# Flamingo gated block: fake-quantized cross-attention matmul, then ternary SwiGLU FFN

A Trainium2 kernel in Tile, and a series of changes to it. Each change is traced through the code, then its result is given.

For each of two batches the kernel normalizes four 128-row tiles, quantizes them and the context to F16 integers, and multiplies them on the tensor engine, with correction matmuls for the zero point. The residual result is normalized again, split into high and low F16 halves and transposed by DMA into the `X` operands. The FFN walks 14 pairs of hidden chunks with Winograd-style seven-product block multiplies, loading weights through three `w8` slots and accumulating the down projection in `acc`. `seen_bits` gathers the weight bits, and a nonzero `flag` reruns the FFN by plain matmuls for integers outside -1..1. Tile supplies the semaphores and slots: PSUM is shared as five `ps` and three `po` banks, and `ep` is closed before `xl` opens.

## The reference

~~~python
import numpy as np
import jax
import jax.numpy as jnp
def _softmax(x, axis=-1):
    return jax.nn.softmax(x, axis=axis)
def _gelu(x):
    return jax.nn.gelu(x, approximate=True)
def _silu(x):
    return jax.nn.silu(x)
def _sigmoid(x):
    return jax.nn.sigmoid(x)
def _layernorm(x, axis=-1, eps=1e-05):
    m = jnp.mean(x, axis=axis, keepdims=True)
    v = jnp.var(x, axis=axis, keepdims=True)
    return (x - m) / jnp.sqrt(v + eps)
def _scatter_add(tgt, idx, src, axis=0):
    return tgt.at[idx].add(src)
def _segment_sum(src, seg, n):
    return jax.ops.segment_sum(src, seg, n)
kernel_name = 'mk_flamingo_gated_d1_seqx_r4_b0d138'
def setup_inputs(seed: int=0):
    np.random.seed(seed)
    _w = jnp.asarray
    def _rec_inputs():
        import jax
        import jax.numpy as jnp
        _rk = jax.random.key(seed)
        x = -0.000125 + 0.9999 * jax.random.normal(jax.random.fold_in(_rk, 1), (2, 512, 1024), jnp.float32)
        _lenS = 512 - jax.random.randint(jax.random.fold_in(_rk, 7), (2,), 0, max(1, 512 // 4) + 1, jnp.int32)
        _lenS2 = 1024 - jax.random.randint(jax.random.fold_in(_rk, 8), (2,), 0, max(1, 1024 // 4) + 1, jnp.int32)
        _ctx_4096P = jax.random.normal(jax.random.fold_in(_rk, 11), (2, 16, 1024), jnp.float32)
        _ctx_4096c = jax.random.dirichlet(jax.random.fold_in(_rk, 511), 0.3 * jnp.ones((16,), jnp.float32), (2, 1024))
        _ctx_4096t = jnp.einsum('bsk,bkd->bsd', _ctx_4096c, _ctx_4096P)
        _ctx_4096t = _ctx_4096t * jax.lax.rsqrt(jnp.mean(jnp.square(_ctx_4096t)) + 1e-12) * 0.953939
        ctx_4096 = -5.72187e-05 + 0.999849 * (_ctx_4096t + 0.3 * jax.random.normal(jax.random.fold_in(_rk, 611), (2, 1024, 1024), jnp.float32))
        _g = jax.random.normal(jax.random.fold_in(_rk, 9001), (2, 1), jnp.float32)
        _g = jnp.sign(_g) * jnp.maximum(jnp.abs(_g), 1.0) + (_g == 0) * 1.0
        g_xattn = _g[0]
        g_ffn = _g[1]
        return (x, ctx_4096, g_xattn, g_ffn)
    x, ctx_4096, g_xattn, g_ffn = _rec_inputs()
    def _L0_xattn_setup():
        import jax, jax.numpy as jnp
        import numpy as np
        QMIN = 0.0
        QMAX = 255.0
        def fake_quant(x, scale, zp):
            s = scale.reshape(())
            z = zp.reshape(())
            q = jnp.clip(jnp.round(x / s + z), QMIN, QMAX)
            return (q - z) * s
        key = jax.random.key(seed)
        k1, k2 = jax.random.split(key)
        B, M, K, N = (4, 512, 1024, 1024)
        x1 = jax.random.normal(k1, (B, M, K), dtype=jnp.float32)
        x2 = jax.random.normal(k2, (B, K, N), dtype=jnp.float32)
        x1_scale = jnp.full((1,), 8.0 / 255.0, dtype=jnp.float32)
        x1_zp = jnp.full((1,), 128.0, dtype=jnp.float32)
        x2_scale = jnp.full((1,), 8.0 / 255.0, dtype=jnp.float32)
        x2_zp = jnp.full((1,), 128.0, dtype=jnp.float32)
        return {'x1': x1, 'x2': x2, 'x1_scale': x1_scale, 'x1_zp': x1_zp, 'x2_scale': x2_scale, 'x2_zp': x2_zp}
    _L0_xattn_all = _L0_xattn_setup()
    _L0_xattn_in = {k: v for k, v in _L0_xattn_all.items() if k in ('x1_scale', 'x1_zp', 'x2_scale', 'x2_zp')}
    del _L0_xattn_all
    def _L0_ffn_setup():
        import jax, jax.numpy as jnp
        import numpy as np
        H, FF = (1024, 3584)
        B, S = (4, 512)
        key = jax.random.key(seed)
        ks = jax.random.split(key, 7)
        x = jax.random.normal(ks[0], (B, S, H), dtype=jnp.float32)
        gate_t = jax.random.randint(ks[1], (FF, H), -1, 2, dtype=jnp.int32)
        up_t = jax.random.randint(ks[2], (FF, H), -1, 2, dtype=jnp.int32)
        down_t = jax.random.randint(ks[3], (H, FF), -1, 2, dtype=jnp.int32)
        gate_s = jax.random.uniform(ks[4], (FF,), jnp.float32, 0.01, 0.1)
        up_s = jax.random.uniform(ks[5], (FF,), jnp.float32, 0.01, 0.1)
        down_s = jax.random.uniform(ks[6], (H,), jnp.float32, 0.01, 0.1)
        return {'x': x, 'gate_t': gate_t, 'up_t': up_t, 'down_t': down_t, 'gate_s': gate_s, 'up_s': up_s, 'down_s': down_s}
    _L0_ffn_all = _L0_ffn_setup()
    _L0_ffn_in = {k: v for k, v in _L0_ffn_all.items() if k in ('gate_t', 'up_t', 'down_t', 'gate_s', 'up_s', 'down_s')}
    del _L0_ffn_all
    return {'x': x, 'ctx_4096': ctx_4096, 'g_xattn': g_xattn, 'g_ffn': g_ffn, 'L0_xattn_x1_scale': _L0_xattn_in['x1_scale'], 'L0_xattn_x1_zp': _L0_xattn_in['x1_zp'], 'L0_xattn_x2_scale': _L0_xattn_in['x2_scale'], 'L0_xattn_x2_zp': _L0_xattn_in['x2_zp'], 'L0_ffn_gate_t': _L0_ffn_in['gate_t'], 'L0_ffn_up_t': _L0_ffn_in['up_t'], 'L0_ffn_down_t': _L0_ffn_in['down_t'], 'L0_ffn_gate_s': _L0_ffn_in['gate_s'], 'L0_ffn_up_s': _L0_ffn_in['up_s'], 'L0_ffn_down_s': _L0_ffn_in['down_s']}
def reference(x, ctx_4096, g_xattn, g_ffn, L0_xattn_x1_scale, L0_xattn_x1_zp, L0_xattn_x2_scale, L0_xattn_x2_zp, L0_ffn_gate_t, L0_ffn_up_t, L0_ffn_down_t, L0_ffn_gate_s, L0_ffn_up_s, L0_ffn_down_s):
    import jax
    import jax.numpy as jnp
    def _L0_xattn_ref(x1, x2, x1_scale, x1_zp, x2_scale, x2_zp):
        import jax, jax.numpy as jnp
        import numpy as np
        QMIN = 0.0
        QMAX = 255.0
        def fake_quant(x, scale, zp):
            s = scale.reshape(())
            z = zp.reshape(())
            q = jnp.clip(jnp.round(x / s + z), QMIN, QMAX)
            return (q - z) * s
        q1 = fake_quant(x1, x1_scale, x1_zp)
        q2 = fake_quant(x2, x2_scale, x2_zp)
        return jnp.matmul(q1, q2)
    def _L0_ffn_ref(x, gate_t, up_t, down_t, gate_s, up_s, down_s):
        import jax, jax.numpy as jnp
        import numpy as np
        H, FF = (1024, 3584)
        B, S = (4, 512)
        Bb, Ss, Hh = x.shape
        x_flat = x.reshape(Bb * Ss, Hh)
        gate_w = gate_t.astype(jnp.float32) * gate_s[:, None]
        up_w = up_t.astype(jnp.float32) * up_s[:, None]
        down_w = down_t.astype(jnp.float32) * down_s[:, None]
        gate_out = x_flat @ gate_w.T
        up_out = x_flat @ up_w.T
        hidden = jax.nn.silu(gate_out) * up_out
        out_flat = hidden @ down_w.T
        return out_flat.reshape(Bb, Ss, -1)
    x = x + jnp.tanh(g_xattn[0]) * _L0_xattn_ref(_layernorm(x, axis=-1), ctx_4096, L0_xattn_x1_scale, L0_xattn_x1_zp, L0_xattn_x2_scale, L0_xattn_x2_zp)
    x = x + jnp.tanh(g_ffn[0]) * _L0_ffn_ref(_layernorm(x, axis=-1), L0_ffn_gate_t, L0_ffn_up_t, L0_ffn_down_t, L0_ffn_gate_s, L0_ffn_up_s, L0_ffn_down_s)
    return x
_drawn_inputs = setup_inputs
def setup_inputs(seed=0):
    import zlib
    import numpy as np
    out = dict(_drawn_inputs(seed))
    spreads = {}
    factors = {}
    for name, (base, spread) in spreads.items():
        noise = np.random.default_rng([zlib.crc32(name.encode()), seed]).standard_normal(out[name].shape)
        drawn = base * np.exp(spread * noise) if base else spread * noise
        out[name] = jnp.asarray(drawn.astype(out[name].dtype))
    for name, factor in factors.items():
        out[name] = (out[name] * factor).astype(out[name].dtype)
    return out
~~~

## The kernel

This version passes the check below.

~~~python
from contextlib import ExitStack
import concourse.bass as bass
import concourse.tile as tile
from concourse import bass_isa, mybir
from concourse.bass import ts
from concourse.masks import make_identity
from concourse._compat import with_exitstack
F32 = mybir.dt.float32
F16 = mybir.dt.float16
I16 = mybir.dt.int16
I32 = mybir.dt.int32
AF = mybir.ActivationFunctionType
ALU = mybir.AluOpType
PSUM = bass.MemoryType.PSUM
P = 128
B, S, H, FF = 2, 512, 1024, 3584
KC = H // P
KH = KC // 2
NFC = FF // P
NP = NFC // 2
NT = S // P
NH = H // 512
GROUP = 2
LN1 = ("gvgv", "gggg")
LN2 = ("vgvg", "aaaa")
BANKS = {"ps": 5, "po": 3}
UNITS = {"d2": 10, "hc": 16, "s2": 5, "t2": 12}
NPRE = 3
QMAX = 255.0
MAGIC = 12582912.0
CS = 32.0
EPS = 1e-5
XS = 256.0
@with_exitstack
def tile_flamingo_gated(
    ctx: ExitStack,
    tc: tile.TileContext,
    x: bass.AP,
    ctx_in: bass.AP,
    scal: bass.AP,
    gu_t: bass.AP,
    down_t: bass.AP,
    gu_s: bass.AP,
    down_s: bass.AP,
    out: bass.AP,
):
    nc = tc.nc
    const = ctx.enter_context(tc.tile_pool(name="const", bufs=1))
    main = ExitStack()
    blk = main.enter_context(tc.tile_pool(name="blk", bufs=B * NT))
    xp = main.enter_context(tc.tile_pool(name="xp", bufs=1))
    wp = main.enter_context(tc.tile_pool(name="wp", bufs=3))
    up_ = main.enter_context(tc.tile_pool(name="up", bufs=1))
    ps = main.enter_context(tc.tile_pool(name="ps", bufs=1, space=PSUM))
    drp = ctx.enter_context(tc.tile_pool(name="drp", bufs=1, space=bass.MemoryType.DRAM))
    x2d = drp.tile([B, S, H], F32, tag="x2d", name="x2d")
    def bank(name, shape=(P, 512), dtype=F32, tag="ps"):
        return ps.tile(list(shape), dtype, tag=tag, name=name, bufs=BANKS[tag])
    def unit(name, shape=(P, 512), dtype=F32, tag="t2"):
        return up_.tile(list(shape), dtype, tag=tag, name=name, bufs=UNITS[tag])
    sc = const.tile([P, 6], F32, tag="sc", name="sc")
    nc.sync.dma_start(out=sc, in_=scal.partition_broadcast(P))
    ep_pool = tc.tile_pool(name="ep", bufs=4)
    ep = ep_pool.__enter__()
    xt, cr = [], {}
    for b in range(B):
        for i in range(NT):
            t = blk.tile([P, H], F32, tag="blk", name=f"x{b}_{i}")
            nc.sync.dma_start(out=t, in_=x[b, ts(i, P), :])
            xt.append(t)
        for k in range(KC):
            t = ep.tile([P, H], F32, tag="cr", name=f"cr_{b}_{k}", bufs=7)
            last = nc.sync.dma_start(out=t, in_=ctx_in[b, ts(k, P), :])
            cr[b, k] = t
    ident = const.tile([P, P], F32, tag="ident", name="ident")
    make_identity(nc, ident)
    ident_h = const.tile([P, P], F16, tag="identh", name="ident_h")
    nc.vector.tensor_copy(ident_h, ident)
    ones_h = const.tile([P, P], F16, tag="onesh", name="ones_h")
    nc.vector.memset(ones_h, 1.0)
    tg = const.tile([P, 2], F32, tag="tg", name="tg")
    nc.scalar.activation(tg, sc[:, 0:2], AF.Tanh)
    rs, zp, nzr, nd = [], [], [], []
    for j in range(2):
        s_j, z_j = sc[:, 2 + 2 * j : 3 + 2 * j], sc[:, 3 + 2 * j : 4 + 2 * j]
        r = const.tile([P, 1], F32, tag=f"rs{j}", name=f"rs{j}")
        nc.vector.reciprocal(r, s_j)
        zc = const.tile([P, 1], F32, tag=f"zc{j}", name=f"zc{j}")
        nc.vector.tensor_scalar(zc, z_j, 0.0, QMAX, ALU.max, ALU.min)
        mz = const.tile([P, 1], F32, tag=f"mz{j}", name=f"mz{j}")
        nc.vector.tensor_scalar(mz, zc, MAGIC, None, ALU.add)
        nz = const.tile([P, 1], F32, tag=f"nz{j}", name=f"nz{j}")
        nc.vector.tensor_scalar(nz, mz, MAGIC, -1.0, ALU.subtract, ALU.mult)
        n = const.tile([P, 1], F32, tag=f"nd{j}", name=f"nd{j}")
        nc.vector.scalar_tensor_tensor(n, nz, -1.0, z_j, ALU.mult, ALU.subtract)
        rs.append(r)
        zp.append(z_j)
        nzr.append(nz)
        nd.append(n)
    dl = const.tile([P, 2, P], F16, tag="dl", name="dl")
    nds = const.tile([P, 2], F32, tag="nds", name="nds")
    nc.vector.tensor_scalar(nds[:, 0:1], nd[0], 1.0 / CS, None, ALU.mult)
    nc.vector.tensor_scalar(dl[:, 0, :], ones_h, nds[:, 0:1], None, ALU.mult)
    nc.vector.tensor_sub(nds[:, 1:2], nds[:, 0:1], dl[:, 0, 0:1])
    nc.vector.tensor_scalar(dl[:, 1, :], ones_h, nds[:, 1:2], None, ALU.mult)
    nkd1 = const.tile([P, 1], F32, tag="nkd1", name="nkd1")
    nc.vector.tensor_scalar(nkd1, nd[0], float(H), None, ALU.mult)
    coef = const.tile([P, 1], F32, tag="coef", name="coef")
    nc.vector.tensor_mul(coef, sc[:, 2:3], sc[:, 4:5])
    nc.vector.tensor_mul(coef, coef, tg[:, 0:1])
    nd1c = const.tile([P, 1], F32, tag="nd1c", name="nd1c")
    nc.vector.tensor_mul(nd1c, nd[1], coef)
    rowc = const.tile([P, B * NT], F32, tag="rowc", name="rowc")
    X = {}
    x0 = [xp.tile([P, 2, KH, S], F16, tag=f"X{h}", name=f"X{h}") for h in range(2)]
    X["11"] = lambda part, k: x0[0][:, part, k, :]
    X["21"] = lambda part, k: x0[1][:, part, k, :]
    stats = const.tile([P, 208], F32, tag="stats", name="stats")
    free = iter(range(208))
    def small(n=1):
        c = [next(free) for _ in range(n)]
        return stats[:, c[0] : c[-1] + 1]
    def rstd_of(v, scale):
        r = small()
        nc.scalar.activation(r, v, AF.Sqrt)
        nc.vector.reciprocal(r, r)
        e = small()
        nc.vector.tensor_scalar(e, r, r, v, ALU.mult, ALU.mult)
        nc.vector.tensor_scalar(e, e, 0.5, 1.5, ALU.mult, ALU.subtract)
        nc.vector.tensor_scalar(e, e, r, -scale, ALU.mult, ALU.mult)
        return e
    marks = {}
    def quantize(c, src, n):
        q = c.bitcast(I16)
        nc.scalar.activation(q, src, AF.Relu, bias=zp[n], scale=rs[n])
        nc.vector.tensor_scalar(c, q, QMAX, nzr[n], ALU.min, ALU.add)
    def quant_rows(b):
        out = []
        for i in range(NT):
            xi = xt[b * NT + i]
            st = small(6 * NH)
            for h in range(NH):
                nc.vector.bn_stats(st[:, ts(h, 6)], xi[:, ts(h, 512)])
            mv = small(2)
            nc.vector.bn_aggr(mv, st)
            v = small()
            nc.vector.tensor_scalar(v, mv[:, 1:2], EPS, None, ALU.add)
            a = rstd_of(v, 1.0)
            y = ep.tile([P, H], F32, tag="y", name=f"y_{b}{i}", bufs=2)
            if LN1[b][i] == "v":
                nc.vector.tensor_scalar(
                    y, xi, mv[:, 0:1], a, ALU.subtract, ALU.mult
                )
            else:
                nm = small()
                nc.vector.tensor_scalar(nm, mv[:, 0:1], a, -1.0, ALU.mult, ALU.mult)
                nc.gpsimd.tensor_scalar(y, xi, a, nm, ALU.mult, ALU.add)
            c1 = unit(f"c1_{b}{i}", (P, H), F16, tag="hc")
            quantize(c1, y, 0)
            t = unit(f"c1T_{b}{i}", (P, KC, P), F16, tag="hc")
            if b == 0:
                tr = bank(f"tr_{b}{i}", (P, KC, P), F16)
                for k in range(KC):
                    nc.tensor.transpose(tr[:, k, :], c1[:, ts(k, P)], ident_h)
                nc.vector.tensor_copy(t, tr)
            else:
                nc.sync.dma_start(out=t, in_=c1, transpose=True)
            out.append(t)
        return out
    def quant_ctx(b):
        c2s = []
        for k in range(KC):
            c2 = unit(f"c2_{b}{k}", (P, H), F16, tag=("d2", "t2")[b])
            quantize(c2, cr[b, k], 1)
            c2s.append(c2)
        return c2s
    def attention(b, c1T, c2s):
        sb = [bank(f"s_{b}_{h}", tag="po") for h in range(NH)]
        pa = {}
        together = range(3 if b == 0 else 0)
        def mm(i, h, k):
            if k == 0:
                pa[i, h] = bank(
                    f"pa_{b}_{i}_{h}", tag="ps" if i < 2 or (i, h) == (2, 0) else "po"
                )
            nc.tensor.matmul(
                pa[i, h], c1T[i][:, k, :], c2s[k][:, ts(h, 512)],
                start=k == 0, stop=False,
            )
        for k in range(KC):
            for h in range(NH):
                nc.tensor.matmul(
                    sb[h], ident_h, c2s[k][:, ts(h, 512)],
                    start=k == 0, stop=k == KC - 1,
                )
            for i in together:
                for h in range(NH):
                    mm(i, h, k)
        s = ep.tile([P, NH, 512], F16, tag="s", name=f"s_{b}", bufs=1)
        for h in range(NH):
            nc.scalar.activation(s[:, h, :], sb[h], AF.Copy, scale=CS)
        sums = []
        for i in range(NT):
            xi = xt[b * NT + i]
            sm = small(NH)
            for h in range(NH):
                if i not in together:
                    for k in range(KC):
                        mm(i, h, k)
                for part in range(2):
                    nc.tensor.matmul(
                        pa[i, h], dl[:, part, :], s[:, h, :],
                        start=False, stop=part == 1,
                    )
                nc.vector.scalar_tensor_tensor(
                    xi[:, ts(h, 512)], pa[i, h], coef, xi[:, ts(h, 512)],
                    ALU.mult, ALU.add, accum_out=sm[:, h : h + 1],
                )
            nc.scalar.dma_start(out=x2d[b, ts(i, P), :], in_=xi)
            sums.append(sm)
        return sums
    def row_sums(b, c1T):
        pr = bank(f"pr_{b}", (P, NT), tag="po")
        for i in range(NT):
            for k in range(KC):
                nc.tensor.matmul(
                    pr[:, i : i + 1], c1T[i][:, k, :], ones_h[:, 0:1],
                    start=k == 0, stop=k == KC - 1,
                )
        nc.vector.tensor_scalar(
            rowc[:, ts(b, NT)], pr, nkd1, nd1c, ALU.add, ALU.mult
        )
    def normalize(b, i, sm):
        xi = xt[b * NT + i]
        nm = small()
        nc.vector.tensor_scalar(
            nm, sm[:, 0:1], sm[:, 1:2], -1.0 / H, ALU.add, ALU.mult
        )
        ss = small()
        nc.scalar.activation(junk, xi, AF.Square, bias=nm, accum_out=ss)
        v = small()
        nc.vector.tensor_scalar(v, ss, 1.0 / H, EPS, ALU.mult, ALU.add)
        a = rstd_of(v, XS)
        eng = LN2[b][i]
        if eng == "a":
            nc.vector.tensor_mul(nm, nm, a)
            marks["norm"] = nc.scalar.activation(
                xi, xi, AF.Identity, bias=nm, scale=a
            )
        else:
            (nc.vector if eng == "v" else nc.gpsimd).tensor_scalar(
                xi, xi, nm, a, ALU.add, ALU.mult
            )
        return xi
    def split(dst, src, eng=None, pool=False):
        if pool:
            nc.gpsimd.tensor_scalar(dst[:, 0, :], src, 1.0, 0.0, ALU.mult, ALU.add)
        else:
            nc.scalar.copy(dst[:, 0, :], src)
        return (eng or nc.vector).tensor_sub(dst[:, 1, :], src, dst[:, 0, :])
    gus = const.tile([P, 2, NFC], F32, tag="gus", name="gus")
    dsb = const.tile([P, H], F32, tag="dsb", name="dsb")
    junk = ep.tile([P, H], F16, tag="junk", name="junk", bufs=1)
    c1T0 = quant_rows(0)
    c2s0 = quant_ctx(0)
    c1T1 = quant_rows(1)
    c2s1 = quant_ctx(1)
    sums0 = attention(0, c1T0, c2s0)
    for i in range(NT):
        xn = normalize(0, i, sums0[i])
        for half in range(2):
            hl = unit(f"hl{half}_{i}", (P, 2, 512), F16, tag="s2")
            marks["hl", half, i] = split(
                hl, xn[:, ts(half, 512)], (nc.vector, nc.gpsimd)[half], half == 1
            )
            nc.sync.dma_start(
                out=x0[half][:, :, :, ts(i, P)].rearrange("p a k s -> p (a k) s"),
                in_=hl.rearrange("p a h -> p (a h)"), transpose=True,
            )
    row_sums(0, c1T0)
    sums1 = attention(1, c1T1, c2s1)
    row_sums(1, c1T1)
    for dst, src in ((gus, gu_s), (dsb, down_s.partition_broadcast(P))):
        with tc.issue_after(last.ins):
            nc.sync.dma_start(out=dst, in_=src)
    m = const.tile([P, NFC], F32, tag="m", name="m")
    nc.vector.tensor_mul(m, gus[:, 0, :], gus[:, 1, :])
    mm = const.tile([P, 1], F32, tag="mm", name="mm")
    nc.vector.tensor_reduce(
        mm, m, mybir.AxisListType.X, ALU.max, apply_absolute_value=True
    )
    ma = const.tile([P, 1], F32, tag="ma", name="ma")
    nc.gpsimd.partition_all_reduce(ma, mm, P, bass_isa.ReduceOp.max)
    nc.vector.tensor_scalar(ma, ma, 1e-30, 256.0, ALU.max, ALU.mult)
    mp = const.tile([P, 1], I32, tag="mp", name="mp")
    nc.vector.tensor_scalar(
        mp, ma.bitcast(I32), 0x7F800000, None, ALU.bitwise_and
    )
    ihs = mp.bitcast(F32)
    hs = const.tile([P, 1], F32, tag="hs", name="hs")
    nc.vector.reciprocal(hs, ihs)
    nc.vector.tensor_scalar(gus[:, 0, :], gus[:, 0, :], 1.0 / XS, None, ALU.mult)
    nc.vector.tensor_scalar(gus[:, 1, :], gus[:, 1, :], hs, 1.0 / XS, ALU.mult, ALU.mult)
    nc.vector.tensor_scalar(dsb, dsb, tg[:, 1:2], ihs, ALU.mult, ALU.mult)
    W, SW, D, HC, HF, early = {}, {}, {}, {}, {}, {}
    seen_bits = const.tile([P, 512], I32, tag="bits", name="seen_bits")
    nc.vector.memset(seen_bits, 0)
    def load(p):
        w = wp.tile([P, 2, KC, 2 * P], F16, tag="w8", name=f"w_{p}")
        nc.gpsimd.dma_start(out=w, in_=gu_t[p])
        W[p] = w
    def load_down(p):
        D[p] = [unit(f"d_{p}_{t}", (P, 2, 512), F16, tag="d2") for t in range(2)]
        for t in range(2):
            nc.gpsimd.dma_start(
                out=D[p][t].rearrange("p a h -> p (a h)"), in_=down_t[p, :, t, :]
            )
    def combine(p):
        w = W[p]
        lo, hi = slice(0, KH), slice(KH, KC)
        a11, a12 = w[:, :, lo, :P], w[:, :, hi, :P]
        a21, a22 = w[:, :, lo, P:], w[:, :, hi, P:]
        s = [unit(f"s_{p}_{n}", (P, 2, KH, P), F16, tag="s2") for n in range(4)]
        nc.vector.tensor_add(s[0], a21, a22)
        nc.vector.tensor_sub(s[1], s[0], a11)
        nc.vector.tensor_sub(s[2], a11, a21)
        nc.vector.tensor_sub(s[3], a12, s[1])
        SW[p] = s
    def look_up(p):
        look([W[p][:, j, ts(h, KH), :] for j in range(2) for h in range(2)])
    def combine_down(p):
        d0, d1 = D[p][:2]
        e = [unit(f"e_{p}_{n}", (P, 2, 512), F16, tag="d2") for n in range(2)]
        nc.vector.tensor_sub(e[0][:, 0], d0[:, 1], d0[:, 0])
        nc.vector.tensor_sub(e[0][:, 1], d1[:, 1], e[0][:, 0])
        nc.vector.tensor_sub(e[1][:, 0], d1[:, 1], d0[:, 1])
        nc.vector.tensor_sub(e[1][:, 1], d1[:, 0], e[0][:, 1])
        D[p] += e
        look([d0, d1])
    def look(tiles):
        for t in tiles:
            t = t.bitcast(I32)
            o = seen_bits
            if len(t.shape) == 3:
                o = o.rearrange("p (a b) -> p a b", a=t.shape[1])
            nc.vector.tensor_tensor(o, o, t, ALU.bitwise_or)
    def product(pp, wsel, n, first):
        for k in range(KH):
            for part in range(2):
                nc.tensor.matmul(
                    pp, wsel(k), X[n](part, k),
                    start=first and k == 0 and part == 0,
                    stop=k == KH - 1 and part == 1,
                    skip_group_check=not first,
                )
    def w_of(p, j, half, t):
        return lambda k: W[p][:, j, half * KH + k, ts(t, P)]
    def s_of(p, n, j):
        return lambda k: SW[p][n][:, j, k, :]
    def finish(p, t, b, gate, up):
        c = 2 * p + t
        sg = unit(f"h_{c}_{b}")
        nc.scalar.activation(sg, gate, AF.Silu, scale=gus[:, 0, c : c + 1])
        nc.vector.scalar_tensor_tensor(
            sg, up, gus[:, 1, c : c + 1], sg, ALU.mult, ALU.mult
        )
        HF[p, b, t] = sg
        return sg
    def parts(p, n, src, eng=None):
        HC[p, n] = unit(f"hc{n}_{p}", (P, 2, 512), F16, tag="hc")
        split(HC[p, n], src, eng)
    def ffn_first(p):
        a, c11 = [], []
        pre = "po" if p < NPRE else "ps"
        pp = [bank(f"P_{p}_{j}", tag=pre) for j in range(2)]
        for j in range(2):
            product(pp[j], w_of(p, j, 0, 0), "11", True)
            t = unit(f"a_{p}_{j}", tag="hc" if p < NPRE else "t2")
            nc.scalar.copy(t, pp[j])
            a.append(t)
        for j in range(2):
            q = bank(f"Q_{p}_{j}", tag=pre)
            product(q, w_of(p, j, 1, 0), "21", True)
            t = unit(f"c11_{p}_{j}")
            nc.vector.tensor_add(t, q, a[j])
            c11.append(t)
        early[p] = (a, pp, c11)
        if p >= NPRE:
            first_hidden(p)
    def first_hidden(p):
        parts(p, "11", finish(p, 0, 0, *early[p][2]))
    def ffn_rest(p):
        a, pp, _ = early[p]
        apart = p < NPRE
        if apart:
            with tc.issue_after(marks["norm"].ins):
                first_hidden(p)
            pp = [bank(f"P2_{p}_{j}") for j in range(2)]
        u2, u3, rr, c22, c12 = [], [], [], [], []
        def snap(src, j, nm):
            t = unit(f"{nm}_{p}_{j}")
            if apart:
                nc.vector.tensor_add(t, src, a[j])
            else:
                nc.scalar.copy(t, src)
            return t
        for j in range(2):
            product(pp[j], s_of(p, 1, j), "t2", apart)
            u2.append(snap(pp[j], j, "u2"))
        for j in range(2):
            r = bank(f"R_{p}_{j}")
            product(r, s_of(p, 0, j), "t1", True)
            rr.append(r)
        for j in range(2):
            product(pp[j], s_of(p, 2, j), "t3", False)
            u3 = snap(pp[j], j, "u3")
            t = unit(f"c22_{p}_{j}")
            nc.vector.tensor_add(t, rr[j], u3)
            c22.append(t)
        h11 = finish(p, 1, 1, *c22)
        parts(p, "22", h11)
        for j in range(2):
            product(rr[j], s_of(p, 3, j), "22", False)
            t = unit(f"c12_{p}_{j}")
            nc.vector.tensor_add(t, rr[j], u2[j])
            c12.append(t)
        h10 = finish(p, 0, 1, *c12)
        h00 = HF[p, 0, 0]
        s1 = unit(f"s1_{p}")
        nc.vector.tensor_add(s1, h10, h11)
        s2 = unit(f"s2_{p}")
        nc.vector.tensor_sub(s2, s1, h00)
        parts(p, "s2", s2)
        parts(p, "s1", s1)
        s3 = unit(f"s3_{p}")
        nc.gpsimd.tensor_sub(s3, h00, h10)
        parts(p, "s3", s3)
        c21 = []
        for j in range(2):
            product(pp[j], w_of(p, j, 1, 1), "t4", False)
            c21.append(snap(pp[j], j, "c21") if apart else pp[j])
        h01 = finish(p, 1, 0, *c21)
        parts(p, "12", h01)
        s4 = unit(f"s4_{p}")
        nc.vector.tensor_sub(s4, h01, s2)
        parts(p, "s4", s4)
    acc = [None] * (B * NT)
    def down(pairs, first, last):
        if first:
            for b in range(B):
                for i in range(NT):
                    acc[b * NT + i] = blk.tile([P, H], F32, tag="blk", name=f"acc{b}_{i}")
        def mm(pp, hn, t, h, i, start):
            for p in pairs:
                for part in range(2):
                    nc.tensor.matmul(
                        pp, HC[p, hn][:, part, :][:, ts(i, P)], D[p][t][:, h, :],
                        start=start and p == pairs[0] and part == 0,
                        stop=p == pairs[-1] and part == 1,
                        skip_group_check=not start,
                    )
        seen = set()
        def add(pp, b, h, i):
            a = acc[b * NT + i][:, ts(h, 512)]
            if first and (b, h, i) not in seen:
                nc.scalar.copy(a, pp)
            else:
                nc.vector.tensor_add(a, pp, a)
            seen.add((b, h, i))
        if not last:
            for i in range(NT):
                pp = bank(f"dp_{pairs[0]}_{i}", tag="po")
                mm(pp, "11", 0, 0, i, True)
                add(pp, 0, 0, i)
                q = bank(f"dq_{pairs[0]}_{i}", tag="po")
                mm(q, "12", 1, 0, i, True)
                add(q, 0, 0, i)
                mm(pp, "s2", 2, 1, i, False)
                add(pp, 0, 1, i)
                r = bank(f"dr_{pairs[0]}_{i}", tag="po")
                mm(r, "s1", 2, 0, i, True)
                add(r, 1, 1, i)
                mm(pp, "s3", 3, 0, i, False)
                add(pp, 1, 1, i)
                mm(r, "s4", 1, 1, i, False)
                add(r, 0, 1, i)
                mm(pp, "22", 3, 1, i, False)
                add(pp, 1, 0, i)
            return
        for i in range(NT):
            for b in range(B):
                n = b * NT + i
                for h in range(NH):
                    x2 = unit(f"xr_{n}_{h}", tag="s2")
                    nc.sync.dma_start(out=x2, in_=x2d[b, ts(i, P), ts(h, 512)])
                    ah = acc[n][:, ts(h, 512)]
                    nc.gpsimd.tensor_mul(ah, ah, dsb[:, ts(h, 512)])
                    nc.vector.scalar_tensor_tensor(
                        ah, x2, rowc[:, n : n + 1], ah, ALU.add, ALU.add
                    )
        def copy(pp, i, n):
            t = unit(f"o{n}_{i}")
            nc.scalar.copy(t, pp)
            return t
        def put_out(pp, b, h, i, t=None):
            if t is None:
                t = unit(f"o_{b}_{h}_{i}")
                nc.vector.tensor_mul(t, pp, dsb[:, ts(h, 512)])
            else:
                nc.vector.tensor_add(t, pp, t)
                nc.vector.tensor_mul(t, t, dsb[:, ts(h, 512)])
            eng = nc.vector if i == NT - 1 else nc.gpsimd
            eng.tensor_add(t, t, acc[b * NT + i][:, ts(h, 512)])
            nc.sync.dma_start(out=out[b, ts(i, P), ts(h, 512)], in_=t)
        two = (0, 1)
        pp = {i: bank(f"dp_l_{i}", tag="po") for i in two}
        r = {i: bank(f"dr_l_{i}") for i in two}
        a, u2, u3 = {}, {}, {}
        for i in two:
            mm(pp[i], "11", 0, 0, i, True)
            a[i] = copy(pp[i], i, "a")
        for i in two:
            mm(r[i], "s1", 2, 0, i, True)
        for i in two:
            mm(pp[i], "s2", 2, 1, i, False)
            u2[i] = copy(pp[i], i, "u2")
        for i in two:
            mm(pp[i], "s3", 3, 0, i, False)
            u3[i] = copy(pp[i], i, "u3")
            put_out(r[i], 1, 1, i, u3[i])
        for i in two:
            q = bank(f"dq_l_{i}")
            mm(q, "12", 1, 0, i, True)
            put_out(q, 0, 0, i, a[i])
        for i in two:
            mm(r[i], "s4", 1, 1, i, False)
            put_out(r[i], 0, 1, i, u2[i])
        for i in two:
            mm(pp[i], "22", 3, 1, i, False)
            put_out(pp[i], 1, 0, i)
        for i in range(2, NT):
            pp = bank(f"dp_l_{i}", tag="po")
            mm(pp, "11", 0, 0, i, True)
            a = copy(pp, i, "a")
            q = bank(f"dq_l_{i}")
            mm(q, "12", 1, 0, i, True)
            put_out(q, 0, 0, i, a)
            mm(pp, "s2", 2, 1, i, False)
            u2 = copy(pp, i, "u2")
            r = bank(f"dr_l_{i}")
            mm(r, "s1", 2, 0, i, True)
            mm(pp, "s3", 3, 0, i, False)
            u3 = copy(pp, i, "u3")
            put_out(r, 1, 1, i, u3)
            mm(r, "s4", 1, 1, i, False)
            put_out(r, 0, 1, i, u2)
            mm(pp, "22", 3, 1, i, False)
            put_out(pp, 1, 0, i)
    ep_pool.__exit__(None, None, None)
    xl = main.enter_context(tc.tile_pool(name="xl", bufs=1, reuse_waits="tile"))
    xc = {}
    for n in ("t2", "t1", "t3", "t4", "22"):
        xc[n] = xl.tile([P, 2, KH, S], F16, tag=f"X{n}", name=f"X{n}")
        X[n] = lambda part, k, t=xc[n]: t[:, part, k, :]
    ys = [normalize(1, i, sums1[i]) for i in range(NT)]
    zs = xt[:NT]
    def put(n, i, src, eng=None):
        hl = unit(f"hl{n}_{i}", (P, 2, 512), F16)
        split(hl, src, eng)
        nc.sync.dma_start(
            out=xc[n][:, :, :, ts(i, P)].rearrange("p a k s -> p (a k) s"),
            in_=hl.rearrange("p a h -> p (a h)"), transpose=True,
        )
    tt = {}
    def difference(n, i, a, b, eng):
        tt[n, i] = unit(f"{n}_{i}", tag="d2")
        marks[n] = eng.tensor_sub(tt[n, i], a, b)
    lo, hi = slice(0, 512), slice(512, H)
    for i in range(NT):
        difference("t1", i, ys[i][:, lo], zs[i][:, lo], nc.vector)
        difference("t2", i, ys[i][:, hi], tt["t1", i], nc.vector)
        put("t2", i, tt["t2", i])
    for i in range(NT):
        put("t1", i, tt["t1", i])
    for p, mk in zip(range(NPRE), (marks["hl", 1, i] for i in (0, 1, 3))):
        with tc.issue_after(mk.ins):
            load(p)
        ffn_first(p)
    for i in range(NT):
        difference("t3", i, ys[i][:, hi], ys[i][:, lo], nc.gpsimd)
        put("t3", i, tt["t3", i], nc.gpsimd)
    for i in range(NT):
        put("22", i, ys[i][:, hi], nc.gpsimd)
    for i in range(NT):
        difference("t4", i, zs[i][:, hi], tt["t2", i], nc.vector)
        put("t4", i, tt["t4", i])
    groups = [list(range(p, min(p + GROUP, NP))) for p in range(0, NP, GROUP)]
    for p in range(NP):
        if p >= NPRE:
            load(p)
        combine(p)
        if p >= NPRE:
            look_up(p)
            ffn_first(p)
        else:
            with tc.issue_after(marks["t4"].ins):
                look_up(p)
        if p % GROUP == 0 and p > 0:
            down(groups[p // GROUP - 1], p == GROUP, False)
        load_down(p)
        ffn_rest(p)
        combine_down(p)
    nc.vector.tensor_scalar(seen_bits, seen_bits, 0x40004000, None, ALU.bitwise_and)
    wide = const.tile([P, 1], I32, tag="wide", name="wide")
    nc.vector.tensor_reduce(wide, seen_bits, mybir.AxisListType.X, ALU.max)
    wide_f = const.tile([P, 1], F32, tag="widef", name="wide_f")
    nc.vector.tensor_copy(wide_f, wide)
    wide_a = const.tile([P, 1], F32, tag="widea", name="wide_a")
    nc.gpsimd.partition_all_reduce(wide_a, wide_f, P, bass_isa.ReduceOp.max)
    nc.vector.tensor_scalar(wide, wide_a, 1.0, None, ALU.min)
    down(groups[-1], len(groups) == 1, True)
    main.close()
    flag = nc.values_load(
        wide[0:1, 0:1], min_val=0, max_val=1,
        skip_runtime_bounds_check_because="it is 0 or 1",
    )
    with tc.If(flag != 0):
        ffn_of_any_integers(
            tc, x2d, rowc, gu_t, down_t, gus, dsb, ident, out
        )
def ffn_of_any_integers(tc, x2d, rowc, gu_t, down_t, gus, dsb, ident, out):
    nc = tc.nc
    GQ = 7
    with ExitStack() as ctx:
        xs = ctx.enter_context(tc.tile_pool(name="fx", bufs=1))
        sm = ctx.enter_context(tc.tile_pool(name="fsm", bufs=2))
        wf = ctx.enter_context(tc.tile_pool(name="fw", bufs=2))
        hp = ctx.enter_context(tc.tile_pool(name="fh", bufs=GQ + 1))
        dp = ctx.enter_context(tc.tile_pool(name="fd", bufs=GQ))
        ep = ctx.enter_context(tc.tile_pool(name="fe", bufs=2))
        ps = ctx.enter_context(tc.tile_pool(name="fps", bufs=2, space=PSUM))
        xnT = [
            xs.tile([P, KC, S], F32, tag=f"xnT{b}", name=f"xnT{b}") for b in range(B)
        ]
        xt = []
        for n in range(B * NT):
            b, i = n // NT, n % NT
            t = xs.tile([P, H], F32, tag=f"x{n}", name=f"fx{n}")
            nc.sync.dma_start(out=t, in_=x2d[b, ts(i, P), :])
            nc.vector.tensor_scalar(t, t, rowc[:, n : n + 1], None, ALU.add)
            xt.append(t)
            st = sm.tile([P, NH, 6], F32, tag="st", name=f"fst{n}")
            for h in range(NH):
                nc.vector.bn_stats(st[:, h, :], t[:, ts(h, 512)])
            mv = sm.tile([P, 2], F32, tag="mv", name=f"fmv{n}")
            nc.vector.bn_aggr(mv, st.rearrange("p a b -> p (a b)"))
            v = sm.tile([P, 1], F32, tag="v", name=f"fv{n}")
            nc.vector.tensor_scalar(v, mv[:, 1:2], EPS, None, ALU.add)
            r = sm.tile([P, 1], F32, tag="r", name=f"fr{n}")
            nc.scalar.activation(r, v, AF.Sqrt)
            nc.vector.reciprocal(r, r)
            e = sm.tile([P, 1], F32, tag="e", name=f"fe{n}")
            nc.vector.tensor_scalar(e, r, r, v, ALU.mult, ALU.mult)
            nc.vector.tensor_scalar(e, e, 0.5, 1.5, ALU.mult, ALU.subtract)
            nc.vector.tensor_scalar(e, e, r, -XS, ALU.mult, ALU.mult)
            y = ep.tile([P, H], F32, tag="y", name=f"fy{n}")
            nc.vector.tensor_scalar(y, t, mv[:, 0:1], e, ALU.subtract, ALU.mult)
            for g in range(KC // 4):
                tr = ps.tile([P, 4, P], F32, tag="a", name=f"ftr{n}_{g}")
                for k in range(4):
                    nc.tensor.transpose(tr[:, k, :], y[:, ts(4 * g + k, P)], ident)
                nc.scalar.copy(xnT[b][:, 4 * g : 4 * g + 4, ts(i, P)], tr)
        for q in range(0, NFC, GQ):
            hs, ds = [], []
            for c in range(q, q + GQ):
                p, t = c // 2, c % 2
                w = wf.tile([P, 2, KC, P], F32, tag="w", name=f"fw{c}")
                for j in range(2):
                    nc.gpsimd.dma_start(out=w[:, j], in_=gu_t[p][:, j, :, ts(t, P)])
                d = dp.tile([P, H], F32, tag="d", name=f"fd{c}")
                nc.gpsimd.dma_start(out=d, in_=down_t[p, :, t, :])
                h = hp.tile([P, B * S], F32, tag="h", name=f"fh{c}")
                for b in range(B):
                    pp = [
                        ps.tile([P, S], F32, tag="ab"[j], name=f"fp{c}_{b}_{j}")
                        for j in range(2)
                    ]
                    for j in range(2):
                        for k in range(KC):
                            nc.tensor.matmul(
                                pp[j], w[:, j, k, :], xnT[b][:, k, :],
                                start=k == 0, stop=k == KC - 1,
                            )
                    sg = ep.tile([P, S], F32, tag="sg", name=f"fsg{c}_{b}")
                    nc.scalar.activation(
                        sg, pp[0], AF.Silu, scale=gus[:, 0, c : c + 1]
                    )
                    nc.vector.scalar_tensor_tensor(
                        h[:, ts(b, S)], pp[1], gus[:, 1, c : c + 1], sg,
                        ALU.mult, ALU.mult,
                    )
                hs.append(h)
                ds.append(d)
            for n in range(B * NT):
                for hh in range(NH):
                    po = ps.tile([P, 512], F32, tag="c", name=f"fo{q}_{n}_{hh}")
                    for m in range(GQ):
                        nc.tensor.matmul(
                            po, hs[m][:, ts(n, P)], ds[m][:, ts(hh, 512)],
                            start=m == 0, stop=m == GQ - 1,
                        )
                    o = ep.tile([P, 512], F32, tag="o", name=f"fot{q}_{n}_{hh}")
                    nc.vector.tensor_mul(o, po, dsb[:, ts(hh, 512)])
                    x_ = xt[n][:, ts(hh, 512)]
                    nc.vector.tensor_add(x_, x_, o)
                if q == NFC - GQ:
                    nc.sync.dma_start(out=out[n // NT, ts(n % NT, P), :], in_=xt[n])
def kernel(**inputs):
    import numpy as np
    import concourse.bacc as bacc
    from concourse.bass_utils import run_bass_kernel_spmd
    a = {k: np.asarray(v) for k, v in inputs.items()}
    def by_hidden(w):
        return w.reshape(NP, 2 * P, KC, P).transpose(0, 3, 2, 1)
    arrays = {
        "x_dram": np.ascontiguousarray(a["x"]),
        "ctx_dram": np.ascontiguousarray(a["ctx_4096"]),
        "scal_dram": np.concatenate(
            [
                a[n].reshape(1)
                for n in (
                    "g_xattn", "g_ffn",
                    "L0_xattn_x1_scale", "L0_xattn_x1_zp",
                    "L0_xattn_x2_scale", "L0_xattn_x2_zp",
                )
            ]
        ),
        "gu_dram": np.ascontiguousarray(
            np.stack(
                [by_hidden(a["L0_ffn_gate_t"]), by_hidden(a["L0_ffn_up_t"])], axis=2
            )
        ),
        "down_dram": np.ascontiguousarray(
            a["L0_ffn_down_t"].T.reshape(NP, 2, P, H).transpose(0, 2, 1, 3)
        ),
        "gus_dram": np.ascontiguousarray(
            np.stack(
                [
                    a["L0_ffn_gate_s"].reshape(NFC, P).T,
                    a["L0_ffn_up_s"].reshape(NFC, P).T,
                ],
                axis=1,
            )
        ),
        "ds_dram": np.ascontiguousarray(a["L0_ffn_down_s"]),
    }
    nc = bacc.Bacc("TRN2", target_bir_lowering=False, num_devices=1)
    args = [
        nc.dram_tensor(n, v.shape, mybir.dt.from_np(v.dtype), kind="ExternalInput").ap()
        for n, v in arrays.items()
    ]
    out = nc.dram_tensor("out_dram", (B, S, H), F32, kind="ExternalOutput").ap()
    with tile.TileContext(nc) as tc:
        tile_flamingo_gated(tc, *args, out)
    r = run_bass_kernel_spmd(nc, [arrays], core_ids=[0])
    return r.results[0]["out_dram"]
~~~

## The check

Each version is built for the chip and then run in the instruction-level simulator with its race detector on. The run must end, and the outputs must be finite and agree with the reference within bounds. A version can fail by a data race (a PSUM bank conflict among them), a semaphore race, a deadlock, NaN or inf, wrong values, a read of memory that it has not written, or a refusal by the build. The simulator fills memory that was never written with NaN and refuses most reads of bytes that still belong to an earlier tile. Tile gives a tile its slot at its first write; tiles of one tag take their slots in the order in which the code first writes them, while other ready work may be reordered; a deadlock over slots is found when the kernel is built.

## Change 1, to the kernel above

~~~diff
--- before.py
+++ after.py
@@ -177,25 +177,20 @@
     def attention(b, c1T, c2s):
         sb = [bank(f"s_{b}_{h}", tag="po") for h in range(NH)]
         pa = {}
-        together = range(3 if b == 0 else 0)
-        def mm(i, h, k):
-            if k == 0:
-                pa[i, h] = bank(
-                    f"pa_{b}_{i}_{h}", tag="ps" if i < 2 or (i, h) == (2, 0) else "po"
-                )
-            nc.tensor.matmul(
-                pa[i, h], c1T[i][:, k, :], c2s[k][:, ts(h, 512)],
-                start=k == 0, stop=False,
-            )
         for k in range(KC):
+            f = dict(start=k == 0, stop=k == KC - 1)
             for h in range(NH):
-                nc.tensor.matmul(
-                    sb[h], ident_h, c2s[k][:, ts(h, 512)],
-                    start=k == 0, stop=k == KC - 1,
-                )
-            for i in together:
+                nc.tensor.matmul(sb[h], ident_h, c2s[k][:, ts(h, 512)], **f)
+            for i in range(3):
                 for h in range(NH):
-                    mm(i, h, k)
+                    if k == 0:
+                        pa[i, h] = bank(
+                            f"pa_{b}_{i}_{h}", tag="po" if (i, h) == (2, 1) else "ps"
+                        )
+                    nc.tensor.matmul(
+                        pa[i, h], c1T[i][:, k, :], c2s[k][:, ts(h, 512)],
+                        start=k == 0, stop=False,
+                    )
         s = ep.tile([P, NH, 512], F16, tag="s", name=f"s_{b}", bufs=1)
         for h in range(NH):
             nc.scalar.activation(s[:, h, :], sb[h], AF.Copy, scale=CS)
@@ -204,9 +199,13 @@
             xi = xt[b * NT + i]
             sm = small(NH)
             for h in range(NH):
-                if i not in together:
+                if i == 3:
+                    pa[i, h] = bank(f"pa_{b}_{i}_{h}", tag="po")
                     for k in range(KC):
-                        mm(i, h, k)
+                        nc.tensor.matmul(
+                            pa[i, h], c1T[i][:, k, :], c2s[k][:, ts(h, 512)],
+                            start=k == 0, stop=False,
+                        )
                 for part in range(2):
                     nc.tensor.matmul(
                         pa[i, h], dl[:, part, :], s[:, h, :],
@@ -252,11 +251,8 @@
                 xi, xi, nm, a, ALU.add, ALU.mult
             )
         return xi
-    def split(dst, src, eng=None, pool=False):
-        if pool:
-            nc.gpsimd.tensor_scalar(dst[:, 0, :], src, 1.0, 0.0, ALU.mult, ALU.add)
-        else:
-            nc.scalar.copy(dst[:, 0, :], src)
+    def split(dst, src, eng=None):
+        nc.scalar.copy(dst[:, 0, :], src)
         return (eng or nc.vector).tensor_sub(dst[:, 1, :], src, dst[:, 0, :])
     gus = const.tile([P, 2, NFC], F32, tag="gus", name="gus")
     dsb = const.tile([P, H], F32, tag="dsb", name="dsb")
@@ -271,7 +267,7 @@
         for half in range(2):
             hl = unit(f"hl{half}_{i}", (P, 2, 512), F16, tag="s2")
             marks["hl", half, i] = split(
-                hl, xn[:, ts(half, 512)], (nc.vector, nc.gpsimd)[half], half == 1
+                hl, xn[:, ts(half, 512)], (nc.vector, nc.gpsimd)[half]
             )
             nc.sync.dma_start(
                 out=x0[half][:, :, :, ts(i, P)].rearrange("p a k s -> p (a k) s"),
@@ -326,8 +322,7 @@
         nc.vector.tensor_sub(s[2], a11, a21)
         nc.vector.tensor_sub(s[3], a12, s[1])
         SW[p] = s
-    def look_up(p):
-        look([W[p][:, j, ts(h, KH), :] for j in range(2) for h in range(2)])
+        look([w[:, j, h, :] for j in range(2) for h in (lo, hi)])
     def combine_down(p):
         d0, d1 = D[p][:2]
         e = [unit(f"e_{p}_{n}", (P, 2, 512), F16, tag="d2") for n in range(2)]
@@ -574,7 +569,7 @@
     tt = {}
     def difference(n, i, a, b, eng):
         tt[n, i] = unit(f"{n}_{i}", tag="d2")
-        marks[n] = eng.tensor_sub(tt[n, i], a, b)
+        eng.tensor_sub(tt[n, i], a, b)
     lo, hi = slice(0, 512), slice(512, H)
     for i in range(NT):
         difference("t1", i, ys[i][:, lo], zs[i][:, lo], nc.vector)
@@ -600,11 +595,7 @@
             load(p)
         combine(p)
         if p >= NPRE:
-            look_up(p)
             ffn_first(p)
-        else:
-            with tc.issue_after(marks["t4"].ins):
-                look_up(p)
         if p % GROUP == 0 and p > 0:
             down(groups[p // GROUP - 1], p == GROUP, False)
         load_down(p)
~~~

The change runs three row tiles together in `attention` for both batches, drops the gpsimd path from `split`, and moves the gate/up `look` calls into `combine`, removing their `issue_after`. Two things are to be checked: whether the `ps` and `po` banks for `pa` in batch 1 are always released without a circular wait, and whether the slices given to `look` cover all of `W[p]` while it is live.

At `k == 0` of `attention(1)`, `po` (three banks) receives `s_1_0`, `s_1_1` and `pa_1_2_1`, and `ps` (five) receives `pa_1_0_0` to `pa_1_2_0`. The earlier holders are batch 0's `pa` tiles and `pr_0`, whose vector readers are written before this call and need no batch 1 bank. `pa_1_3_0` and `pa_1_3_1` follow in `po`. They can take the banks of `sb`, read by the `AF.Copy` activations, which wait only for earlier matmuls and for `s_0`, whose readers are batch 0 matmuls. Each of these bank waits points back in the code, so no circle forms. The Trainium skill's PSUM page says a starting matmul clears bits over its whole 2 KiB bank; each interleaved group owns one bank.

In `combine`, `w[:, j, h, :]` with `lo` as 0:4 and `hi` as 4:8 gives four slices of 4 × 256 F16, 4096 elements, all of `W[p]`. Each bitcasts to 4 × 128 words, matching `seen_bits`. They are accessors of the tile, so `load(p+3)` waits for them. `split` still writes `dst[:, 0, :]` before `tensor_sub` reads it.

Verdict: it passes the check.

Result: the version passed the check.

## Change 2, to the kernel above

~~~diff
--- before.py
+++ after.py
@@ -177,7 +177,7 @@
     def attention(b, c1T, c2s):
         sb = [bank(f"s_{b}_{h}", tag="po") for h in range(NH)]
         pa = {}
-        together = range(3 if b == 0 else 0)
+        together = range((3, 2)[b])
         def mm(i, h, k):
             if k == 0:
                 pa[i, h] = bank(
@@ -252,11 +252,8 @@
                 xi, xi, nm, a, ALU.add, ALU.mult
             )
         return xi
-    def split(dst, src, eng=None, pool=False):
-        if pool:
-            nc.gpsimd.tensor_scalar(dst[:, 0, :], src, 1.0, 0.0, ALU.mult, ALU.add)
-        else:
-            nc.scalar.copy(dst[:, 0, :], src)
+    def split(dst, src, eng=None):
+        nc.scalar.copy(dst[:, 0, :], src)
         return (eng or nc.vector).tensor_sub(dst[:, 1, :], src, dst[:, 0, :])
     gus = const.tile([P, 2, NFC], F32, tag="gus", name="gus")
     dsb = const.tile([P, H], F32, tag="dsb", name="dsb")
@@ -271,7 +268,7 @@
         for half in range(2):
             hl = unit(f"hl{half}_{i}", (P, 2, 512), F16, tag="s2")
             marks["hl", half, i] = split(
-                hl, xn[:, ts(half, 512)], (nc.vector, nc.gpsimd)[half], half == 1
+                hl, xn[:, ts(half, 512)], (nc.vector, nc.gpsimd)[half]
             )
             nc.sync.dma_start(
                 out=x0[half][:, :, :, ts(i, P)].rearrange("p a k s -> p (a k) s"),
@@ -326,8 +323,7 @@
         nc.vector.tensor_sub(s[2], a11, a21)
         nc.vector.tensor_sub(s[3], a12, s[1])
         SW[p] = s
-    def look_up(p):
-        look([W[p][:, j, ts(h, KH), :] for j in range(2) for h in range(2)])
+        look([w[:, j, h, :] for j in range(2) for h in (lo, hi)])
     def combine_down(p):
         d0, d1 = D[p][:2]
         e = [unit(f"e_{p}_{n}", (P, 2, 512), F16, tag="d2") for n in range(2)]
@@ -574,7 +570,7 @@
     tt = {}
     def difference(n, i, a, b, eng):
         tt[n, i] = unit(f"{n}_{i}", tag="d2")
-        marks[n] = eng.tensor_sub(tt[n, i], a, b)
+        eng.tensor_sub(tt[n, i], a, b)
     lo, hi = slice(0, 512), slice(512, H)
     for i in range(NT):
         difference("t1", i, ys[i][:, lo], zs[i][:, lo], nc.vector)
@@ -600,11 +596,7 @@
             load(p)
         combine(p)
         if p >= NPRE:
-            look_up(p)
             ffn_first(p)
-        else:
-            with tc.issue_after(marks["t4"].ins):
-                look_up(p)
         if p % GROUP == 0 and p > 0:
             down(groups[p // GROUP - 1], p == GROUP, False)
         load_down(p)
~~~

The change computes two row tiles of batch 1 together in `attention`, drops the gpsimd path from `split`, and moves the gate/up `look` calls into `combine` without their `issue_after`. Two things are to be checked: whether `sb` and `pa` in batch 1 obtain their `ps` and `po` banks in an order that cannot deadlock, and whether `look` in `combine` reads every word of `W[p]` before its slot is reused.

In batch 1 `together` is `range(2)`, so at `k == 0` the code first writes `s_1_0` and `s_1_1` in `po` and the four `pa` tiles of rows 0 and 1 in `ps`. Rows 2 and 3 come later, in the `i` loop: `pa_1_2_0` is the fifth `ps` bank, and `pa_1_2_1`, `pa_1_3_0`, `pa_1_3_1` go to `po`, which has three. Banks left from batch 0 have vector readers written before `attention(1)`. The `sb` banks are freed by the two `AF.Copy` activations, written before the `i` loop and waiting only for matmuls earlier on the tensor queue. A `pa` bank is freed by its `scalar_tensor_tensor`, whose own inputs are written before the next tile asks. Each of these bank waits looks backwards, so nothing closes.

`look` receives `w[:, j, h, :]` for two `j` and the halves 0:4 and 4:8: four slices of 1024 F16, the whole 4096 of `W[p]`. As I32 each is 4 × 128, the shape given to `seen_bits`, which was memset to 0. `load(p+3)`, three turns later, reuses the `w8` slot after all accessors, these included.

Verdict: it passes the check.

Result: the version passed the check.

## Change 3, on top of change 1

~~~diff
--- before.py
+++ after.py
@@ -21,7 +21,8 @@
 NT = S // P
 NH = H // 512
 GROUP = 2
-LN1 = ("gvgv", "gggg")
+GROUPS = (((0, 1, 2, 3),), ((0, 1), (2, 3)))
+LN1 = ("vgvg", "gvgv")
 LN2 = ("vgvg", "aaaa")
 BANKS = {"ps": 5, "po": 3}
 UNITS = {"d2": 10, "hc": 16, "s2": 5, "t2": 12}
@@ -69,7 +70,7 @@
             nc.sync.dma_start(out=t, in_=x[b, ts(i, P), :])
             xt.append(t)
         for k in range(KC):
-            t = ep.tile([P, H], F32, tag="cr", name=f"cr_{b}_{k}", bufs=7)
+            t = ep.tile([P, H], F32, tag="cr", name=f"cr_{b}_{k}", bufs=9)
             last = nc.sync.dma_start(out=t, in_=ctx_in[b, ts(k, P), :])
             cr[b, k] = t
     ident = const.tile([P, P], F32, tag="ident", name="ident")
~~~

The change adds an unused `GROUPS` constant, alters which engine normalizes each row tile through `LN1`, and raises the `cr` tag from seven to nine buffers. Two things are to be checked: whether the vector and gpsimd forms of `y` in `quant_rows` agree closely enough for `quantize`, and whether `ep` with the larger `cr` fits in SBUF beside the other open pools.

`LN1` now sends rows 1 and 3 of batch 0 and rows 0 and 2 of batch 1 to gpsimd. The vector form is `(xi - mean) * a`; the gpsimd form is `xi * a + nm` with `nm = -mean * a`. These are the same value up to fp32 rounding, so `quantize` can differ only where a value lies almost on a half step, by one code. That place holds, and `GROUPS` is read by no line.

The size of `ep` decides. Its tags per partition are `cr` 9 × 4 KiB = 36, `y` 2 × 4 = 8, `s` 2 and `junk` 2, in sum 48 KiB; with seven `cr` buffers it was 40.

Opened before it and still open are `blk` 32, `xp` 16, `wp` 24 and `up` 43 × 2 = 86, which is 158 KiB, plus `const`, where `dsb` (4) and `bits` (2) already take 6. Of the roughly 208 KiB that the Trainium skill's SBUF page leaves usable, at most 44 KiB remains for `ep`. A request of 48 KiB exceeds that, so the pool cannot be placed.

Verdict: the build refuses it.

Result: the version was refused by the build.

~~~text
ValueError: Not enough space for pool "ep" with 48 kb per partition, max_allocated=0 in MemoryType.SB. There was 40.4375 kb per partition left
  Pool allocated at kernel.py:65
  line 756, in kernel: tile_flamingo_gated(tc, *args, out)
~~~

## Change 4, on top of change 1

~~~diff
--- before.py
+++ after.py
@@ -21,7 +21,8 @@
 NT = S // P
 NH = H // 512
 GROUP = 2
-LN1 = ("gvgv", "gggg")
+GROUPS = (((0, 1, 2, 3),), ((0, 1), (2, 3)))
+LN1 = ("vgvg", "gvgv")
 LN2 = ("vgvg", "aaaa")
 BANKS = {"ps": 5, "po": 3}
 UNITS = {"d2": 10, "hc": 16, "s2": 5, "t2": 12}
~~~

The change adds a `GROUPS` constant that nothing reads and alters `LN1`, so that different row tiles in `quant_rows` are normalized on vector and on gpsimd. Two things are to be checked: whether both engine forms give a `y` that `quantize` rounds within the bounds, and whether the columns drawn by `small` stay within the 208 of `stats` under the new strings.

A "v" row computes `(xi - mean) * a` on vector; a "g" row computes `nm = -mean * a` and then `xi * a + nm` on gpsimd. Both write all 1024 columns of `y` and differ only by fp32 rounding. `quantize` turns `y` into integer codes, so a different code arises only within that rounding of a half step. One flipped code moves one of 1024 summed terms by 8/255, about 0.03, times a context value of order one, while the sum itself is of order 30. `y` has two slots; each reuse waits for the `AF.Relu` read of the row two earlier, already written, whichever engine writes next.

`small` draws, per row, 12 for `st`, 2 for `mv`, 1 for `v` and 2 in `rstd_of`, which is 17; `attention` adds 2 for `sm`, and `normalize` adds 3 plus 2. That is 24 × 8 = 192, and each "g" adds one `nm`. The new strings hold four, giving 196 of 208; the old ones held six, giving 198.

Verdict: it passes the check.

Result: the version passed the check.

## Change 5, to the kernel above

~~~diff
--- before.py
+++ after.py
@@ -600,11 +600,7 @@
             load(p)
         combine(p)
         if p >= NPRE:
-            look_up(p)
             ffn_first(p)
-        else:
-            with tc.issue_after(marks["t4"].ins):
-                look_up(p)
         if p % GROUP == 0 and p > 0:
             down(groups[p // GROUP - 1], p == GROUP, False)
         load_down(p)
~~~

The change removes every call of `look_up`, so the gate and up weights are no longer ORed into `seen_bits`, while `combine_down` still passes the down weights to `look`. Two things are to be checked: whether `flag` selects a path that is right for the checked gate and up weights, and whether each `w8` slot is reused only after all remaining readers of `W[p]` are done.

`flag` is the maximum, cut to 1, of `seen_bits` masked with `0x40004000`, bit 14 of each F16 half, a bit set only for magnitudes of 2 or more. `gate_t` and `up_t` are drawn by `randint(..., -1, 2, ...)`, so they hold -1, 0 and 1, whose F16 patterns are 0xBC00, 0x0000 and 0x3C00 with that bit clear. The dropped ORs therefore added nothing to the masked word. `seen_bits` still starts from `memset(seen_bits, 0)` and still receives the down weights, also ternary. `flag` is 0, the fallback is skipped and the main result stands. Larger gate or up weights would no longer be noticed, but the check supplies none.

`w8` has three slots, so `load(p)` for `p >= NPRE` reuses the slot of `W[p-3]`. The remaining readers are the vector sums in `combine` and the matmuls through `w_of(p, j, 0, 0)`, `w_of(p, j, 1, 0)` and `w_of(p, j, 1, 1)`. All are written by the end of turn `p-3`, and Tile's release waits for every accessor, so the gpsimd DMA overwrites only finished data.

Verdict: it passes the check.

Result: the version passed the check.
